# A change to a kernel

A Trainium2 kernel in raw Bass. Each change is traced through the code before it is run; then its result is given, and at the end why.

## The inputs

From the reference program:

~~~python
kernel_name = 'mk_gnn_resnorm_d1_gnn_r8_9e3543'
~~~

The reference program's inputs, by name, type and shape:

~~~text
x: float32 [384, 1024]
src: int32 [6144]
dst: int32 [6144]
edge_type_5: int32 [6144]
L0_gnn_edge_type_weights: float32 [4]
L0_gnn_wq: float32 [1024, 1024]
L0_gnn_bq: float32 [1024]
L0_gnn_wk: float32 [1024, 1024]
L0_gnn_bk: float32 [1024]
L0_gnn_wv: float32 [1024, 1024]
L0_gnn_bv: float32 [1024]
L0_gnn_wiq: float32 [1024, 1024]
L0_gnn_biq: float32 [1024]
L0_gnn_wik: float32 [1024, 1024]
L0_gnn_bik: float32 [1024]
L0_gnn_wiv: float32 [1024, 1024]
L0_gnn_biv: float32 [1024]
L0_gnn_wo: float32 [1024, 1024]
L0_gnn_bo: float32 [1024]
~~~

## The kernel

This version passes the check below. Parts that the changes do not touch are left out, as marked.

~~~python
from contextlib import ExitStack
import concourse.bass as bass
import numpy as np
from concourse import mybir
F32 = mybir.dt.float32
F32R = mybir.dt.float32r
BF16 = mybir.dt.bfloat16
FP16 = mybir.dt.float16
I32 = mybir.dt.int32
ACT = mybir.ActivationFunctionType
ALU = mybir.AluOpType
AX_X = mybir.AxisListType.X
ds = bass.ds
P = 128
N = 384
NT = N // P
F = 1024
KT = F // P
HEADS = 16
D = F // HEADS
PAIRS = HEADS // 2
HALF = 512
ETYPES = 4
LN_EPS = 1e-5
E = 6144
CHUNKS = E // P
# ... lines 27 to 34 stand in the diff
PAIR_TILE = IV_TILE + KT
WO_TILE = PAIR_TILE + 2 * PAIRS
TILES = WO_TILE + KT
LAST_TILES = TILES - RING
# ... lines 39 to 46 stand in the diff
OUT_PIECES = [[(6, HALVES[0]), (7, HALVES[1])], [(0, HALVES[0]), (1, HALVES[1])],
# ... lines 48 to 61 stand in the diff
        def sem(name):
            return ctx.enter_context(nc.semaphore(name))
# ... lines 64 to 74 left out
        EVEN_HIGH, EVEN_LOW, ODD_LOW, ODD_HIGH, ZERO, ODD_AGAIN = range(6)
        probs = sb("probs", [P, 2 * NT, N], F32)
        mask = sb("mask", [P, NT, N], F32)
        ident = sb("ident", [P, P], F32)
        res = sb("res", [P, NT, F], F32)
        row = sb("row", [P, F], F32)
# ... lines 81 to 84 left out
        std = sb("std", [P, NT], F32)
        rstd, shift = sb("rstd", [P, NT], F32), sb("shift", [P, NT], F32)
        v2_flat = v2[:, :, :].rearrange("p a b -> p (a b)")
        h_hi_flat, h_lo_flat = (h[:, :, :].rearrange("p b n -> p (b n)") for h in (h_hi, h_lo))
        def w_part(t, s, cols):
            if isinstance(t, int) and t >= LAST_TILES:
                place = slice((t - LAST_TILES) * F + cols.start, (t - LAST_TILES) * F + cols.stop)
                return h_hi_flat[:, place], h_lo_flat[:, place]
# ... lines 93 to 138 stand in the diff
        def pt_bank(a, g):
            if isinstance(a, int) and a == PAIRS - 1:
# ... lines 141 to 149 stand in the diff
            step = last - first
            return vp[:, par, :, :].rearrange("p n (z d) -> p n z d", z=6)[:, :, first:last + 1:step, :]
        raw_loaded = [sem(f"raw_loaded{s}") for s in range(RING)]
        x_loaded = [sem(f"x_loaded{s}") for s in range(KT)]
# ... lines 154 to 159 stand in the diff
        x_hi_done, x_lo_done = sem("x_hi_done"), sem("x_lo_done")
        w_hi_done, w_lo_dve, w_lo_pool = sem("w_hi_done"), sem("w_lo_dve"), sem("w_lo_pool")
        q_doubled = sem("q_doubled")
        first_half_hi, first_half_lo = sem("first_half_hi"), sem("first_half_lo")
        tile_done = sem("tile_done")
        acc_hi = sem("acc_hi")
        acc_free = sem("acc_free")
# ... lines 167 to 175 stand in the diff
        scores_seen = sem("scores_seen")
        scores_ready, masked, exp_done, probs_ready = (
            sem(n) for n in ("scores_ready", "masked", "exp_done", "probs_ready"))
        pt_ready, pt_hi_done, pt_lo_done, pv_done = (
            sem(n) for n in ("pt_ready", "pt_hi_done", "pt_lo_done", "pv_done"))
        half_done, sum_done = sem("half_done"), sem("sum_done")
# ... lines 182 to 186 left out
        dve_step = sem("dve_step")
        act_step = sem("act_step")
        pool_step = sem("pool_step")
        block = ctx.enter_context(nc.Block())
        @block.sync
        def _(sp):
            def first_tile(s):
# ... lines 194 to 232 stand in the diff
                        sp.wait_ge(out_act, 2 * n + h + 1)
                    else:
                        sp.wait_ge((out_dve, out_act)[h], (1, 2 * n + 1)[h])
                    sp.dma_start(out[n * P:(n + 1) * P, half], res[:, n, half]).then_inc(stored, 16)
# ... lines 237 to 254 stand in the diff
            def v_low(a, par):
                pool.wait_ge(vp_hi_done, a + 1)
                highs, lows = v_slots(par, EVEN_HIGH, ODD_HIGH), v_slots(par, EVEN_LOW, ODD_LOW)
# ... lines 258 to 262 left out
            def att_low(a):
                pool.wait_ge(att_hi_done, a + 1)
# ... lines 265 to 275 stand in the diff
                if not (isinstance(j, int) and j == 0):
# ... lines 277 to 294 left out
            for i in range(RING):
# ... lines 296 to 299 left out
                low_part(LAST_TILES + i, i)
        @block.scalar
# ... lines 302 to 309 stand in the diff
            def split(t, s, raws):
# ... lines 311 to 313 left out
            for k in range(KT):
                act.wait_ge(x_loaded[k], 16)
                nc.scalar.activation(x_hi[:, k, :], x_raw(k), ACT.Copy).then_inc(x_hi_done, 1)
            act.wait_ge(raw_loaded[1], 16)
# ... lines 318 to 323 stand in the diff
                    late = first and s < LEAD
# ... lines 325 to 327 left out
                    nc.scalar.activation(h_hi[:, ds(t, 1), :].rearrange("p a n -> p (a n)"), acc[s % 2][:, 0:N],
# ... lines 329 to 359 stand in the diff
                act.wait_ge(tile_done, t + 1)
                for h in range(2):
                    here = slice(h * D, (h + 1) * D)
                    ins = nc.scalar.activation((q_high, k_parts)[which][here, 2 * slot + h, :],
                                               acc[which][here, 0:N], ACT.Identity, bias=bcol[here, ds(u, 1)])
                ins.then_inc(acc_hi, 1)
# ... lines 366 to 452 left out
            for n in range(NT):
# ... lines 454 to 457 left out
                for half in HALVES if n < NT - 1 else HALVES[1:]:
                    nc.scalar.activation(res[:, n, half], res[:, n, half], ACT.Identity, bias=shift[:, n:n + 1],
                                         scale=rstd[:, n:n + 1]).then_inc(out_act, 1)
        @block.vector
        def _(dve):
            steps = [0, 0]
            def then_settle(ins):
                steps[1] += 1
                ins.then_inc(dve_step, 1)
# ... lines 467 to 483 stand in the diff
            low_part(0, 0)
            for k in range(KT):
                dve.wait_ge(x_hi_done, k + 1)
                nc.vector.tensor_tensor(x_lo[:, k, :], x_raw(k), x_hi[:, k, :].bitcast(F32),
                                        ALU.subtract).then_inc(x_lo_done, 1)
            half = HALVES[0]
            dve.wait_ge(first_half_hi, 1)
# ... lines 491 to 561 stand in the diff
                    out=h_lo[:, ds(t, 1), :].rearrange("p a n -> p (a n)"), in0=acc[s % 2][:, 0:N],
                    scalar=bcol[:, ds(t, 1)],
                    in1=h_hi[:, ds(t, 1), :].rearrange("p a n -> p (a n)").bitcast(F32),
                    op0=ALU.add, op1=ALU.subtract).then_inc(acc_free, 1)
# ... lines 566 to 601 stand in the diff
                assert steps[1] == STEPS_PER_GROUP
# ... lines 603 to 639 stand in the diff
                    if 2 * n + h < 5:
                        dve.wait_ge(v2_acc, 2 * n + h + 1)
                    else:
                        dve.wait_ge(tile_done, PAIR_TILE)
# ... lines 644 to 655 left out
            def add_halves(a, h):
                dve.wait_ge(half_done, 2 * a + (h + 1))
                if h == 0 and not (isinstance(a, int) and a == 0):
                    dve.wait_ge(att_lo_done, a)
                here = slice(h * D, (h + 1) * D)
                nc.vector.tensor_tensor(att_sum[here, :], out_bank[h][here, 0:N], att_half[here, :], ALU.add)\
                    .then_inc(sum_done, 1)
# ... lines 663 to 668 left out
            def normalise(a, tiles):
# ... lines 670 to 672 left out
                for i in tiles:
                    nc.vector.tensor_scalar(probs[:, i, :], probs[:, i, :], row_inv[:, i:i + 1], None,
                                            ALU.mult).then_inc(probs_ready, 1)
            def pt_low(a, groups):
                for g in groups:
                    dve.wait_ge(pt_hi_done, 2 * NT * a + (g + 1))
                    nc.vector.tensor_tensor(pt_lo[:, g % 3, :], pt_bank(a, g)[:, 0:N],
# ... lines 680 to 702 stand in the diff
                pt_low(a, (3,))
            def step(j, par):
                t = PAIR_TILE + 2 * j
# ... lines 706 to 712 stand in the diff
                else:
                    evacuate_pair(L1_TILES + 2 * j, par, 0)
# ... lines 715 to 721 stand in the diff
            before = steps[0] + steps[1]
            with dve.Fori(1, PAIRS // 2) as jj:
                new_part(2 * SOFTMAX_STEPS * jj + (before - 2 * SOFTMAX_STEPS))
                step(2 * jj, 0)
                step(2 * jj + 1, 1)
# ... lines 727 to 742 stand in the diff
                    part = res[:, n, cols]
                    dve.wait_ge(y_ready, 2 * n + i + 1)
                    then_settle(nc.vector.tensor_tensor(part, bank[b][:, 0:cols.stop - cols.start], part, ALU.add))
                    ins = nc.vector.bn_stats(stats[:, n, 6 * i:6 * i + 6], part)
# ... lines 747 to 754 left out
            nc.vector.tensor_scalar(left, left, mean_var[:, n, 0:1], rstd[:, n:n + 1],
# ... lines 756 to 764 stand in the diff
                pe.matmul(out_ps, w_hi[:, s, cols], moving_lo, start=False, stop=False)
                return pe.matmul(out_ps, w_lo[:, s, cols], moving_hi, start=False, stop=(k == KT - 1))
            def by_nodes(pieces, t, left_hi, left_lo, start, stop):
                last = []
                for i, (left, which) in enumerate(((left_hi, 0), (left_hi, 1), (left_lo, 0))):
                    for b, cols in pieces:
                        ins = pe.matmul(bank[b][:, 0:cols.stop - cols.start], left,
                                        w_part(t, t % RING, cols)[which],
                                        start=(start and i == 0), stop=(stop and i == 2))
# ... lines 774 to 798 stand in the diff
                    by_halves = first and s == 1
# ... lines 800 to 803 left out
                    pe.wait_ge(acc_free, t + 1)
                    for k in range(KT):
                        if first and s == 0:
                            pe.wait_ge(x_lo_done, k + 1)
                        if by_halves and k == KT // 2:
# ... lines 809 to 818 stand in the diff
            for k in range(KT):
                t = IV_TILE + k
                tile_ready(t)
                if k == 0:
                    pe.wait_ge(acc_free, L1_TILES + 1)
# ... lines 824 to 831 stand in the diff
                    if k == KT - 1:
                        last[0].then_inc(v2_acc, 1)
# ... lines 834 to 843 stand in the diff
                    pe.wait_ge(q_doubled, 2 * a + 2)
# ... lines 845 to 860 left out
            def values(a, par, g):
# ... lines 862 to 876 left out
                else:
                    product(high, pt_lo)
                    ins = product(both, pt_hi, stop=True)
                ins.then_inc(pv_done, 1)
            def step(j, par):
                start = isinstance(j, int) and j < 1
                more = not (isinstance(j, int) and j < 2)
# ... lines 884 to 890 stand in the diff
                                         h_lo[:, which * KT + k, :])
                        if k == KT - 1:
                            ins.then_inc(tile_done, 1)
# ... lines 894 to 911 left out
            with pe.Fori(1, PAIRS // 2) as jj:
                step(2 * jj, 0)
# ... lines 914 to 920 stand in the diff
                                k == 0, k == KT - 1)
            a = PAIRS - 1
            left, right = slice(0, 1), slice(1, 2)
            pe.wait_ge(acc_free, L1_TILES + 1 + 2 * PAIRS)
# ... lines 925 to 969 left out
def kernel(x, src, dst, edge_type_5, L0_gnn_edge_type_weights, L0_gnn_wq, L0_gnn_bq, L0_gnn_wk, L0_gnn_bk,
# ... lines 971 to 981 left out
                              by_in(L0_gnn_wo)])
# ... lines 983 to 989 stand in the diff
        "weights": weights,
# ... lines 991 to 997 left out
    nc = _bacc.Bacc("TRN2", target_bir_lowering=False, num_devices=1)
# ... lines 999 to 1006 stand in the diff
~~~

## The check

Each version is built for the chip and then run in the instruction-level simulator with its race detector on. The run must end, and the outputs must be finite and agree with the reference within bounds. A version can fail by a data race, a semaphore race, a deadlock, NaN or inf, wrong values, a read of memory that it has not written, or a refusal by the build. The simulator fills memory that was never written with NaN and refuses most reads of bytes that still belong to an earlier tile.

## Change 1, to the kernel above

~~~diff
--- before.py
+++ after.py
@@ -27,8 +27,9 @@
 GC = 8
 GROUPS = CHUNKS // GC
 GE = GC * P
-PACK = 8
-DH = N // PACK
+WC = 4
+WINDOWS = CHUNKS // WC
+BEYOND = float(1 << 18)
 RING = 4
 L1_TILES = 3 * KT
 IV_TILE = L1_TILES
@@ -39,8 +40,8 @@
 SCORE_PLACES = (3, 4, 5)
 TRANSPOSES_FROM, VALUES_FROM = 2, 5
 LEAD = 2
-POOL_COLS = 832
-FIRST_TILES, FIRST_COLS = LEAD + RING, 448
+FIRST_COLS = 448
+SHARED_TILES = 2
 WARM_UP = 16
 HALVES = (slice(0, HALF), slice(HALF, F))
 V2_PIECES = [[(2 * n + h, HALVES[h]) for h in range(2)] for n in range(NT)]
@@ -48,14 +49,10 @@
               [(2, HALVES[0]), (3, slice(HALF, F - HALF // 2)), (4, slice(F - HALF // 2, F))]]
 NEG = -3.0e38
 SCALE = 1.0 / 8.0
-BITS = slice(0, DH)
-CODES = slice(DH, 2 * DH)
 def pool_cols(t):
-    if isinstance(t, int) and t == 1:
-        return slice(HALF, HALF + HALF // 2)
-    return slice(0, FIRST_COLS if isinstance(t, int) and t < FIRST_TILES else POOL_COLS)
+    return slice(HALF, HALF + HALF // 2) if t else slice(0, FIRST_COLS)
 def gnn_layer(nc, x_t, x_rows, weights, bias_cols, bias_rows, edge_weights, edge_cols, edge_rows,
-              key_rows, src_rows, out):
+              key_rows, mask_cells, out):
     with ExitStack() as ctx:
         def sb(name, shape, dt):
             return ctx.enter_context(nc.sbuf_tensor(name, shape, dt))
@@ -93,46 +90,21 @@
             return w_hi[:, s, cols], w_lo[:, s, cols]
         def x_raw(k):
             return v2_flat[:, N * k:N * (k + 1)]
-        v2_16 = v2_flat.bitcast(BF16)
-        node_hot = v2_16[:, 0:NT * GE].rearrange("p (t e) -> p t e", t=NT)
-        edge_hot = v2_16[:, NT * GE:2 * NT * GE].rearrange("p (c s) -> p c s", c=GC)
         keyb = probs[:, :, :].rearrange("p a b -> p (a b)")[:, 0:2 * GE].rearrange("p (s e) -> p s e", s=2)
         res_flat = res[:, :, :].rearrange("p a b -> p (a b)")
-        srcb = res_flat[:, 0:GE].bitcast(FP16).rearrange("p (s e) -> p s e", s=2)
-        later = res_flat[:, GE:GE + GE // 2].bitcast(BF16)
-        sel, picked = (res_flat[:, GE + GE // 2 + i * N:GE + GE // 2 + (i + 1) * N].rearrange("p (c d) -> p c d", c=GC)
-                       for i in range(2))
+        later = res_flat[:, 0:WC * P // 2].bitcast(BF16)
+        unread = res_flat[:, GE:2 * GE].bitcast(mybir.dt.uint8).rearrange("p (s e) -> p s e", s=8)
         ec = sb("ec", [P, 3, CHUNKS], I32)
         er = sb("er", [CHUNKS, 2, P], I32)
         er_key = sb("er_key", [CHUNKS, P], F32)
-        er_src = sb("er_src", [CHUNKS, P], FP16)
-        src_neg, key = (sb(n, [P, CHUNKS], F32) for n in ("src_neg", "key"))
-        dhi, dlo3, bit, one_i, code_i, packed_i = (
-            sb(n, [P, CHUNKS], I32) for n in ("dhi", "dlo3", "bit", "one_i", "code_i", "packed_i"))
-        dlo = sb("dlo", [P, CHUNKS], I32)
-        four = sb("four", [P, CHUNKS], F32)
-        bitf, codef = sb("bitf", [P, CHUNKS], F32), sb("codef", [P, CHUNKS], F32)
-        iota_i = sb("iota_i", [P, N], I32)
-        iota_h = sb("iota_h", [P, N], FP16)
-        unread = res_flat[:, 3 * GE - 3 * GE // 4:3 * GE].bitcast(mybir.dt.uint8).rearrange("p (s e) -> p s e", s=3)
-        node_i = sb("node_i", [P, NT], I32)
-        node_f = sb("node_f", [P, NT], F32)
-        mov = sb("mov", [P, GC, 2 * DH], BF16)
-        table = sb("table", [P, NT, 2 * DH], F32)
-        table_bits = sb("table_bits", [P, NT, DH], BF16)
-        n_later = sb("n_later", [P, GC], F32)
-        occ_i, hit = sb("occ_i", [P, GC], I32), sb("hit", [P, GC], I32)
-        lose, win_bit, win_code = (sb(n, [P, GC], F32) for n in ("lose", "win_bit", "win_code"))
+        key = sb("key", [P, CHUNKS], F32)
+        cell = sb("cell", [P, CHUNKS], I32)
+        cell_value, one_value = sb("cell_value", [P, CHUNKS], F32), sb("one_value", [P, 5, CHUNKS], F32)
+        n_later = sb("n_later", [P, CHUNKS], F32)
         ew, ew_abs, ew_exp, ew_ln, ew_pos, soft = (
             sb(n, [P, ETYPES], F32) for n in ("ew", "ew_abs", "ew_exp", "ew_ln", "ew_pos", "soft"))
-        tab_i = sb("tab_i", [P, NT, DH], I32)
-        ident4 = sb("ident4", [P, P], F32)
-        diag = picked.rearrange("p c d -> p (c d)").rearrange("p (t n) -> p t n", t=NT)
-        att_half = iota_i[:, :].bitcast(F32)
-        att_sum = mov[:, :, :].rearrange("p c d -> p (c d)").bitcast(F32)
-        field = probs[:, 0:NT, :].bitcast(I32).rearrange("p t (d r) -> p t d r", r=PACK)
-        pick1 = probs[:, 0:NT, :]
-        codes = probs[:, NT:2 * NT, :]
+        zeros = sb("zeros", [P, P], F32)
+        att_half, att_sum = (sb(n, [P, N], F32)[:, :] for n in ("att_half", "att_sum"))
         bank = [ctx.enter_context(nc.psum_tensor(f"bank{i}", [P, HALF], F32)) for i in range(8)]
         acc = bank[6:8]
         score_bank = [bank[i] for i in (0, 1, 2, 3, 0, 1)]
@@ -141,9 +113,6 @@
                 return bank[(2, 3)[g % 2]]
             return bank[(0, 2, 3)[g % 3]]
         out_bank = [bank[i] for i in (4, 5)]
-        gather_ps = bank[5][:, 0:GC * DH].rearrange("p (c d) -> p c d", c=GC)
-        scatter_ps, last_scatter_ps = (b[:, 0:NT * 2 * DH].rearrange("p (t d) -> p t d", t=NT)
-                                       for b in (bank[4], acc[1]))
         def v_pair(a):
             return v2[:, :, ds(a * P, P)].rearrange("p n (h d) -> p n h d", h=2)
         def v_slots(par, first, last):
@@ -154,6 +123,10 @@
         small_loaded = sem("small_loaded")
         edges_loaded = sem("edges_loaded")
         scratch_stored = sem("scratch_stored")
+        table_made, table_filled = sem("table_made"), sem("table_filled")
+        values_ready = sem("values_ready")
+        cells_ready, cells_stored = sem("cells_ready"), sem("cells_stored")
+        mask_loaded = sem("mask_loaded")
         rows_loaded = sem("rows_loaded")
         res_loaded = sem("res_loaded")
         biv_loaded, bo_loaded = sem("biv_loaded"), sem("bo_loaded")
@@ -167,9 +140,6 @@
         consts = sem("consts")
         consts_dve = sem("consts_dve")
         edge_prep = sem("edge_prep")
-        node_hot_ready, edge_hot_ready, mov_ready, table_ready = (
-            sem(n) for n in ("node_hot_ready", "edge_hot_ready", "mov_ready", "table_ready"))
-        gathered, scattered = sem("gathered"), sem("scattered")
         softplus_ln = sem("softplus_ln")
         v2_acc, v2_ready = sem("v2_acc"), sem("v2_ready")
         vp_hi_done, vp_done = sem("vp_hi_done"), sem("vp_done")
@@ -194,39 +164,43 @@
                 sp.dma_start(w_raw[:, s, :], weights[s, :, :]).then_inc(raw_loaded[s], 16)
             def load_tile(t, s):
                 sp.wait_ge(w_hi_done, t - RING + 1)
-                sp.wait_ge(w_lo_dve, t - RING + 1)
-                sp.wait_ge(w_lo_pool, t - RING + 1)
+                if t - RING >= PAIR_TILE:
+                    sp.wait_ge(w_lo_pool, t - RING + 1 - PAIR_TILE + SHARED_TILES)
+                else:
+                    sp.wait_ge(w_lo_dve, t - RING + 1)
+                    if t < RING + SHARED_TILES:
+                        sp.wait_ge(w_lo_pool, t - RING + 1)
                 sp.dma_start(w_raw[:, s, :], weights[ds(t, 1), :, :].rearrange("a p n -> (a p) n"))\
                   .then_inc(raw_loaded[s], 16)
             def load_rows(g, slot):
                 sp.dma_start(keyb[:, slot, :], key_rows[ds(g, 1), :].to_broadcast([P, GE]))\
-                  .then_inc(rows_loaded, 16)
-                sp.dma_start(srcb[:, slot, :], src_rows[ds(g, 1), :].to_broadcast([P, GE]))\
                   .then_inc(rows_loaded, 16)
             first_tile(0)
             for k in range(KT):
                 sp.dma_start(x_raw(k), x_t[:, k, :]).then_inc(x_loaded[k], 16)
             first_tile(1)
             sp.dma_start(bcol[:, :], bias_cols).then_inc(small_loaded, 16)
-            sp.dma_start(ew[:, :], edge_weights.to_broadcast([P, ETYPES])).then_inc(small_loaded, 16)
             sp.wait_ge(edge_prep, 1)
             sp.dma_start(key_rows.rearrange("g (c e) -> (g c) e", e=P), er_key[:, :]).then_inc(scratch_stored, 16)
-            sp.dma_start(src_rows.rearrange("g (c e) -> (g c) e", e=P), er_src[:, :]).then_inc(scratch_stored, 16)
             first_tile(2)
-            sp.wait_ge(scratch_stored, 32)
+            sp.wait_ge(scratch_stored, 16)
             load_rows(0, 0)
             first_tile(3)
-            with sp.Fori(1, GROUPS) as g:
-                for s in range(RING):
-                    load_tile(RING * g + s, s)
-                    if s == 1:
-                        sp.wait_ge(rows_loaded, 32 * g)
-                        sp.wait_ge(mov_ready, g)
-                        load_rows(g, ds(g % 2, 1))
-            sp.dma_start(row[:, :], bias_rows[0:1, :].to_broadcast([P, F])).then_inc(biv_loaded, 16)
-            with sp.Fori(GROUPS, TILES // RING) as g:
-                for s in range(RING):
-                    load_tile(RING * g + s, s)
+            for s in range(RING):
+                load_tile(RING + s, s)
+            load_rows(1, 1)
+            sp.wait_ge(table_made, 1)
+            sp.dma_start(mask_cells.rearrange("(t p n) a -> p t (n a)", t=NT, p=P), mask[:, :, :])\
+              .then_inc(table_filled, 16)
+            for t in range(2 * RING, TILES):
+                load_tile(t, t % RING)
+                g, s = divmod(t, RING)
+                if s == 1 and g < GROUPS:
+                    sp.wait_ge(rows_loaded, 16 * g)
+                    sp.wait_ge(cells_ready, g - 1)
+                    load_rows(g, g % 2)
+                if t == RING * GROUPS - 1:
+                    sp.dma_start(row[:, :], bias_rows[0:1, :].to_broadcast([P, F])).then_inc(biv_loaded, 16)
             for n in range(NT):
                 for h, half in enumerate(HALVES):
                     if n < NT - 1:
@@ -237,18 +211,16 @@
             sp.wait_ge(stored, 16 * 2 * NT)
         @block.gpsimd
         def _(pool):
-            nc.gpsimd.iota(iota_i[:, :], pattern=[[1, N]], base=0, channel_multiplier=0).then_inc(consts, 1)
-            nc.gpsimd.iota(node_i[:, :], pattern=[[P, NT]], base=0, channel_multiplier=1).then_inc(consts, 1)
             nc.gpsimd.memset(later[:, :], 1.0).then_inc(pool_step, 1)
             nc.gpsimd.memset(ident[:, :], 0.0).then_inc(pool_step, 1)
             pool.wait_ge(pool_step, 2)
             nc.gpsimd.affine_select(out=later[:, :], in_=later[:, :], compare_op=ALU.is_gt, fill=0.0, base=0,
-                                    pattern=[[1, GE]], channel_multiplier=-1).then_inc(consts, 1)
+                                    pattern=[[1, WC * P]], channel_multiplier=-1).then_inc(consts, 1)
             nc.gpsimd.affine_select(out=ident[:, :], in_=ident[:, :], compare_op=ALU.not_equal, fill=1.0, base=0,
                                     pattern=[[1, P]], channel_multiplier=-1).then_inc(consts, 1)
             def low_part(t, s):
                 pool.wait_ge(w_hi_done, t + 1)
-                cols = pool_cols(t)
+                cols = pool_cols(t) if isinstance(t, int) and t < SHARED_TILES else slice(0, F)
                 hi, lo = w_part(t, s, cols)
                 nc.gpsimd.tensor_tensor(lo, w_raw[:, s, cols], hi.bitcast(F32), ALU.subtract)\
                     .then_inc(w_lo_pool, 1)
@@ -265,11 +237,25 @@
                 nc.gpsimd.tensor_tensor(att_lo[:, ds(a, 1), :].rearrange("p a n -> p (a n)"), att_sum,
                                         att_hi[:, ds(a, 1), :].rearrange("p a n -> p (a n)").bitcast(F32),
                                         ALU.subtract).then_inc(att_lo_done, 1)
-            for t in range(FIRST_TILES):
+            for t in range(SHARED_TILES):
+                low_part(t, t)
+            pool.wait_ge(table_filled, 16)
+            pool.wait_ge(values_ready, 1)
+            for w in range(WINDOWS):
+                if w % (GC // WC) == 0:
+                    pool.wait_ge(cells_ready, w // (GC // WC) + 1)
+                if w:
+                    pool.wait_ge(cells_stored, 16 * WC * w)
+                for c in range(WC * w, WC * (w + 1)):
+                    nc.gpsimd.indirect_dma_start(
+                        out=mask_cells, out_offset=bass.IndirectOffsetOnAxis(ap=cell[:, c:c + 1], axis=0),
+                        in_=cell_value[:, c:c + 1], in_offset=None, bounds_check=N * N - 1, oob_is_err=False)\
+                        .then_inc(cells_stored, 16)
+            pool.wait_ge(cells_stored, 16 * CHUNKS)
+            pool.dma_start(mask[:, :, :], mask_cells.rearrange("(t p n) a -> p t (n a)", t=NT, p=P))\
+                .then_inc(mask_loaded, 16)
+            for t in range(PAIR_TILE, PAIR_TILE + LEAD):
                 low_part(t, t % RING)
-            with pool.Fori(1, PAIR_TILE // RING) as g:
-                for s in range(RING):
-                    low_part(RING * g + (s + LEAD), (s + LEAD) % RING)
             def step(j, par):
                 t = PAIR_TILE + 2 * j
                 s0 = (2 * par + LEAD) % RING
@@ -302,8 +288,9 @@
         def _(act):
             act.dma_start(er[:, :, :], edge_rows).then_inc(edges_loaded, 16)
             act.dma_start(ec[:, :, :], edge_cols).then_inc(edges_loaded, 16)
+            act.dma_start(ew[:, :], edge_weights.to_broadcast([P, ETYPES])).then_inc(small_loaded, 16)
             act.wait_ge(consts_dve, 1)
-            nc.scalar.activation(std[:, 0:1], ident4[:, 0:1], ACT.Copy)
+            nc.scalar.activation(std[:, 0:1], zeros[:, 0:1], ACT.Copy)
             def high_part(t, s, raws):
                 act.wait_ge(raw_loaded[s], 16 * raws)
                 nc.scalar.activation(w_part(t, s, slice(0, F))[0], w_raw[:, s, :], ACT.Copy).then_inc(w_hi_done, 1)
@@ -318,6 +305,11 @@
             for half, done in zip(HALVES, (first_half_hi, w_hi_done)):
                 nc.scalar.activation(w_hi[:, 1, half], w_raw[:, 1, half], ACT.Copy).then_inc(done, 1)
             act.wait_ge(small_loaded, 32)
+            nc.scalar.activation(ew_abs[:, :], ew[:, :], ACT.Abs).then_inc(act_step, 1)
+            act.wait_ge(act_step, 1)
+            nc.scalar.activation(ew_exp[:, :], ew_abs[:, :], ACT.Exp, scale=-1.0).then_inc(act_step, 1)
+            act.wait_ge(act_step, 2)
+            nc.scalar.activation(ew_ln[:, :], ew_exp[:, :], ACT.Ln, bias=1.0).then_inc(softplus_ln, 1)
             def group(g, first=False):
                 for s in range(RING):
                     t = RING * g + s
@@ -329,31 +321,9 @@
                                          ACT.Identity, bias=bcol[:, ds(t, 1)]).then_inc(acc_hi, 1)
                     if late:
                         high_part(t + LEAD, s + LEAD, 1)
-                    if s == 1:
-                        if first:
-                            act.wait_ge(x_lo_done, KT)
-                            act.wait_ge(consts_dve, 2)
-                        else:
-                            act.wait_ge(scattered, g)
-                    if s in (1, 2):
-                        for c in range(GC // 2 * (s - 1), GC // 2 * s):
-                            ins = nc.scalar.activation(edge_hot[:, c, :], iota_h[:, :], ACT.Square,
-                                                       bias=src_neg[:, ds(GC * g + c, 1)])
-                        ins.then_inc(act_step, 1)
-                    if s == 3:
-                        for c in range(2):
-                            act.wait_ge(act_step, 2 * g + 2)
-                            part = edge_hot[:, GC // 2 * c:GC // 2 * (c + 1), :]
-                            ins = nc.scalar.activation(part, part, ACT.Relu, bias=1.0, scale=-1.0)
-                        ins.then_inc(edge_hot_ready, 1)
             group(0, first=True)
             with act.Fori(1, GROUPS) as g:
                 group(g)
-            nc.scalar.activation(ew_abs[:, :], ew[:, :], ACT.Abs).then_inc(act_step, 1)
-            act.wait_ge(act_step, 2 * GROUPS + 1)
-            nc.scalar.activation(ew_exp[:, :], ew_abs[:, :], ACT.Exp, scale=-1.0).then_inc(act_step, 1)
-            act.wait_ge(act_step, 2 * GROUPS + 2)
-            nc.scalar.activation(ew_ln[:, :], ew_exp[:, :], ACT.Ln, bias=1.0).then_inc(softplus_ln, 1)
             for t in range(IV_TILE, PAIR_TILE):
                 split(t + LEAD, (t + LEAD) % RING, (t + LEAD) // RING + 1)
             def evacuate(t, u, slot, which):
@@ -467,17 +437,15 @@
                 dve.wait_ge(dve_step, steps[0] + steps[1])
             def new_part(before):
                 steps[0], steps[1] = before, 0
-            nc.vector.memset(ident4[:, :], 0.0).then_inc(consts_dve, 1)
+            nc.vector.memset(zeros[:, :], 0.0).then_inc(consts_dve, 1)
             nc.vector.memset(vp[:, :, :, ZERO * D:(ZERO + 1) * D].bitcast(F32), 0.0).then_inc(acc_free, 2)
-            nc.vector.memset(table[:, :, :], 0.0).then_inc(gathered, 1)
-            nc.vector.memset(one_i[:, :], 1).then_inc(mov_ready, 1)
+            nc.vector.memset(mask[:, :, :], NEG)
             dve.wait_ge(edges_loaded, 32)
-            then_settle(nc.vector.tensor_copy(er_src[:, :], er[:, 0, :]))
             nc.vector.scalar_tensor_tensor(out=er_key[:, :], in0=er[:, 0, :], scalar=float(N), in1=er[:, 1, :],
                                            op0=ALU.mult, op1=ALU.add).then_inc(edge_prep, 1)
             def low_part(t, s):
                 dve.wait_ge(w_hi_done, t + 1)
-                cols = slice(pool_cols(t).stop, F)
+                cols = slice(pool_cols(t).stop, F) if isinstance(t, int) and t < SHARED_TILES else slice(0, F)
                 hi, lo = w_part(t, s, cols)
                 nc.vector.tensor_tensor(lo, w_raw[:, s, cols], hi.bitcast(F32), ALU.subtract)\
                     .then_inc(w_lo_dve, 1)
@@ -491,71 +459,46 @@
             nc.vector.tensor_tensor(w_lo[:, 1, half], w_raw[:, 1, half], w_hi[:, 1, half].bitcast(F32),
                                     ALU.subtract).then_inc(first_half_lo, 1)
             low_part(1, 1)
-            src_i, dst_i, typ_i = ec[:, 0, :], ec[:, 1, :], ec[:, 2, :]
-            nc.vector.tensor_scalar(src_neg[:, :], src_i, -1.0, None, ALU.mult)
-            nc.vector.scalar_tensor_tensor(out=key[:, :], in0=src_i, scalar=float(N), in1=dst_i,
-                                           op0=ALU.mult, op1=ALU.add)
-            nc.vector.tensor_scalar(dhi[:, :], dst_i, 3, None, ALU.logical_shift_right)
-            nc.vector.tensor_scalar(four[:, :], typ_i, 0.0, float(ETYPES), ALU.is_equal, ALU.mult)
-            then_settle(nc.vector.tensor_scalar(dlo[:, :], dst_i, PACK - 1, None, ALU.bitwise_and))
-            nc.vector.tensor_tensor(bit[:, :], one_i[:, :], dlo[:, :], ALU.logical_shift_left)
-            nc.vector.tensor_tensor(code_i[:, :], four[:, :], typ_i, ALU.add)
-            then_settle(nc.vector.tensor_scalar(dlo3[:, :], dlo[:, :], 3.0, None, ALU.mult))
-            then_settle(nc.vector.tensor_tensor(packed_i[:, :], code_i[:, :], dlo3[:, :], ALU.logical_shift_left))
-            nc.vector.tensor_copy(bitf[:, :], bit[:, :])
-            nc.vector.tensor_copy(codef[:, :], packed_i[:, :])
-            dve.wait_ge(consts, 4)
-            nc.vector.tensor_copy(iota_h[:, :], iota_i[:, :]).then_inc(consts_dve, 1)
-            then_settle(nc.vector.tensor_copy(node_f[:, :], node_i[:, :]))
-            def one_hots_by_node(g, slot, first=False):
-                dve.wait_ge(rows_loaded, 32 * g + 32)
-                if not first:
-                    dve.wait_ge(gathered, g)
-                    for t in range(NT):
-                        ins = nc.vector.tensor_scalar(node_hot[:, t, :],
-                                                      srcb[:, slot, :].rearrange("p a e -> p (a e)"),
-                                                      node_f[:, t:t + 1], None, ALU.is_equal)
-                    ins.then_inc(node_hot_ready, 1)
-                    dve.wait_ge(mov_ready, g + 1)
-                nc.vector.tensor_tensor(sel[:, :, :], iota_i[:, None, 0:DH].to_broadcast([P, GC, DH]),
-                                        dhi[:, ds(GC * g, GC)].unsqueeze(2).to_broadcast([P, GC, DH]),
-                                        ALU.is_equal)
+            dve.wait_ge(consts, 2)
+            then_settle(nc.vector.scalar_tensor_tensor(out=key[:, :], in0=ec[:, 0, :], scalar=float(N),
+                                                       in1=ec[:, 1, :], op0=ALU.mult, op1=ALU.add))
+            def value_table():
+                then_settle(nc.vector.tensor_scalar(ew_pos[:, :], ew[:, :], 0.0, None, ALU.max))
+                dve.wait_ge(softplus_ln, 1)
+                then_settle(nc.vector.tensor_tensor(soft[:, :], ew_ln[:, :], ew_pos[:, :], ALU.add))
+                then_settle(nc.vector.tensor_scalar(soft[:, :], soft[:, :], 1.0 / SCALE, None, ALU.mult))
+                for t in range(NT):
+                    block_t = mask[:, t, t * P:(t + 1) * P]
+                    ins = nc.vector.tensor_scalar(block_t, ident[:, :], 0.0, NEG, ALU.is_equal, ALU.mult)
+                then_settle(ins)
+                for t in range(NT):
+                    block_t = mask[:, t, t * P:(t + 1) * P]
+                    ins = nc.vector.scalar_tensor_tensor(out=block_t, in0=ident[:, :],
+                                                         scalar=soft[:, ETYPES - 1:ETYPES], in1=block_t,
+                                                         op0=ALU.mult, op1=ALU.add)
+                ins.then_inc(table_made, 1)
+                for c in range(ETYPES + 1):
+                    w = (c - 1) % ETYPES
+                    ins = nc.vector.tensor_scalar(one_value[:, c, :], ec[:, 2, :], float(c), soft[:, w:w + 1],
+                                                  ALU.is_equal, ALU.mult)
+                then_settle(ins)
+                nc.vector.reduce_sum(cell_value[:, :], one_value[:, :, :].rearrange("p v c -> p c v"), axis=AX_X)\
+                    .then_inc(values_ready, 1)
             def count_later(g, slot, chunks):
                 for c in chunks:
-                    n = GE - P * c
-                    dve.wait_ge(dve_step, steps[0] + steps[1] - 2)
+                    n = P * (WC - c % WC)
+                    nc.vector.scalar_tensor_tensor(
+                        out=unread[:, c, 0:n],
+                        in0=keyb[:, slot, P * c:P * c + n].rearrange("p a e -> p (a e)"),
+                        scalar=key[:, ds(GC * g + c, 1)], in1=later[:, 0:n],
+                        op0=ALU.is_equal, op1=ALU.mult, accum_out=n_later[:, ds(GC * g + c, 1)]).then_inc(dve_step, 1)
                     steps[1] += 1
-                    nc.vector.scalar_tensor_tensor(
-                        out=unread[:, c % 3, 0:n], in0=keyb[:, slot, P * c:GE].rearrange("p a e -> p (a e)"),
-                        scalar=key[:, ds(GC * g + c, 1)], in1=later[:, 0:n],
-                        op0=ALU.is_equal, op1=ALU.mult, accum_out=n_later[:, c:c + 1]).then_inc(dve_step, 1)
-            def choose(g, first=False):
+            def choose_cells(g):
                 mine = ds(GC * g, GC)
-                lost = n_later
-                if first:
-                    dve.wait_ge(dve_step, steps[0] + steps[1])
-                else:
-                    dve.wait_ge(gathered, g + 1)
-                    then_settle(nc.vector.tensor_tensor(picked[:, :, :], gather_ps, sel[:, :, :], ALU.mult))
-                    with nc.allow_low_precision(reason="one term of each sum counts, an integer below 256"):
-                        then_settle(nc.vector.reduce_sum(occ_i[:, :], picked[:, :, :], axis=AX_X))
-                    then_settle(nc.vector.tensor_tensor(hit[:, :], occ_i[:, :], bit[:, mine], ALU.bitwise_and))
-                    lost = lose
-                    then_settle(nc.vector.tensor_tensor(lost[:, :], hit[:, :], n_later[:, :], ALU.add))
-                nc.vector.scalar_tensor_tensor(out=win_bit[:, :], in0=lost[:, :], scalar=0.0, in1=bitf[:, mine],
-                                               op0=ALU.is_equal, op1=ALU.mult)
-                then_settle(nc.vector.scalar_tensor_tensor(out=win_code[:, :], in0=lost[:, :], scalar=0.0,
-                                                           in1=codef[:, mine], op0=ALU.is_equal, op1=ALU.mult))
-                nc.vector.tensor_tensor(mov[:, :, BITS], sel[:, :, :],
-                                        win_bit[:, :].unsqueeze(2).to_broadcast([P, GC, DH]), ALU.mult)
-                nc.vector.tensor_tensor(mov[:, :, CODES], sel[:, :, :],
-                                        win_code[:, :].unsqueeze(2).to_broadcast([P, GC, DH]), ALU.mult)\
-                    .then_inc(mov_ready, 1)
-            def add_to_table(g, sums, cols=slice(0, 2 * DH)):
-                dve.wait_ge(scattered, g)
-                then_settle(nc.vector.tensor_tensor(table[:, :, cols], sums[:, :, cols], table[:, :, cols],
-                                                    ALU.add))
-                nc.vector.tensor_copy(table_bits[:, :, :], table[:, :, BITS]).then_inc(table_ready, 1)
+                dve.wait_ge(dve_step, steps[0] + steps[1])
+                nc.vector.scalar_tensor_tensor(out=cell[:, mine], in0=n_later[:, mine], scalar=BEYOND,
+                                               in1=key[:, mine], op0=ALU.mult, op1=ALU.add)\
+                    .then_inc(cells_ready, 1)
             def evacuate(t, s):
                 dve.wait_ge(acc_hi, t + 1)
                 nc.vector.scalar_tensor_tensor(
@@ -566,36 +509,20 @@
             dve.wait_ge(small_loaded, 32)
             def group(g, slot, first=False):
                 t = RING * g
-                if first:
-                    evacuate(t, 0)
-                    low_part(t + LEAD, 2)
-                    one_hots_by_node(g, slot, first)
-                    count_later(g, slot, range(0, 1))
-                else:
-                    one_hots_by_node(g, slot)
-                    low_part(t + LEAD, 2)
-                    count_later(g, slot, range(0, 1))
-                    evacuate(t, 0)
-                    add_to_table(g, scatter_ps)
-                if first:
-                    evacuate(t + 1, 1)
-                low_part(t + LEAD + 1, 3)
-                count_later(g, slot, range(1, 3))
-                if not first:
-                    evacuate(t + 1, 1)
-                count_later(g, slot, range(3, 5))
-                low_part(t + LEAD + 2, 0)
-                if first:
-                    evacuate(t + 2, 2)
-                count_later(g, slot, range(5, GC))
-                if not first:
-                    evacuate(t + 2, 2)
-                choose(g, first)
-                low_part(t + LEAD + 3, 1)
-                evacuate(t + 3, 3)
+                for s in range(RING):
+                    low_part(t + LEAD + s, (LEAD + s) % RING)
+                    if s == 0:
+                        dve.wait_ge(rows_loaded, 16 * g + 16)
+                    if not first:
+                        count_later(g, slot, range(2 * s, 2 * s + 1))
+                    evacuate(t + s, s)
+                    if first and s == 1:
+                        value_table()
+                    count_later(g, slot, range(2 * s, 2 * s + 2) if first else range(2 * s + 1, 2 * s + 2))
+                choose_cells(g)
             group(0, ds(0, 1), first=True)
             before = steps[1]
-            STEPS_PER_GROUP = 6 + GC
+            STEPS_PER_GROUP = GC
             with dve.Fori(1, GROUPS) as g:
                 new_part(STEPS_PER_GROUP * g + (before - STEPS_PER_GROUP))
                 group(g, ds(g % 2, 1))
@@ -603,37 +530,8 @@
             new_part(STEPS_PER_GROUP * (GROUPS - 1) + before)
             def lows(t):
                 low_part(t + LEAD, (t + LEAD) % RING)
-            lows(IV_TILE)
-            lows(IV_TILE + 1)
-            add_to_table(GROUPS, last_scatter_ps, CODES)
-            then_settle(nc.vector.tensor_copy(tab_i[:, :, :], table[:, :, CODES]))
-            for r in range(PACK):
-                ins = nc.vector.tensor_scalar(field[:, :, :, r], tab_i[:, :, :], 3 * r, PACK - 1,
-                                              ALU.logical_shift_right, ALU.bitwise_and)
-            then_settle(ins)
-            then_settle(nc.vector.tensor_copy(codes, field[:, :, :, :].rearrange("p t d r -> p t (d r)")))
-            then_settle(nc.vector.tensor_scalar(ident4[:, :], ident[:, :], float(ETYPES), None, ALU.mult))
-            for t in range(NT):
-                ins = nc.vector.scalar_tensor_tensor(out=diag[:, t, :], in0=codes[:, t, t * P:(t + 1) * P],
-                                                     scalar=0.0, in1=ident4[:, :], op0=ALU.is_equal,
-                                                     op1=ALU.mult)
-            then_settle(ins)
-            for t in range(NT):
-                block_t = codes[:, t, t * P:(t + 1) * P]
-                ins = nc.vector.tensor_tensor(block_t, block_t, diag[:, t, :], ALU.add)
-            then_settle(ins)
-            lows(IV_TILE + 2)
-            then_settle(nc.vector.tensor_scalar(ew_pos[:, :], ew[:, :], 0.0, None, ALU.max))
-            dve.wait_ge(softplus_ln, 1)
-            then_settle(nc.vector.tensor_tensor(soft[:, :], ew_ln[:, :], ew_pos[:, :], ALU.add))
-            then_settle(nc.vector.tensor_scalar(soft[:, :], soft[:, :], 1.0 / SCALE, None, ALU.mult))
-            then_settle(nc.vector.tensor_scalar(mask[:, :, :], codes, 0.0, NEG, ALU.is_equal, ALU.mult))
-            for c in range(ETYPES):
-                then_settle(nc.vector.tensor_scalar(pick1, codes, float(c + 1), soft[:, c:c + 1],
-                                                    ALU.is_equal, ALU.mult))
-                then_settle(nc.vector.tensor_tensor(mask[:, :, :], mask[:, :, :], pick1, ALU.add))
-                lows(IV_TILE + 3 + c)
-            lows(IV_TILE + 7)
+            for t in range(IV_TILE, PAIR_TILE - LEAD):
+                lows(t)
             dve.wait_ge(biv_loaded, 16)
             for n in range(NT):
                 for h in range(2):
@@ -680,23 +578,21 @@
                                             pt_hi[:, g % 3, :].bitcast(F32), ALU.subtract)\
                         .then_inc(pt_lo_done, 1)
             def attention(a, u=None, par=None):
-                if not (isinstance(a, int) and a == 0):
+                if isinstance(a, int) and a == 0:
+                    dve.wait_ge(mask_loaded, 16)
+                else:
                     dve.wait_ge(pt_ready, 2 * NT * a)
                 for i in range(5):
                     mask_scores(a, i)
                 normalise(a, (0, 2))
                 normalise(a, (4,))
                 mask_scores(a, 5)
-                if u is None:
-                    low_part(WO_TILE + 3, 3)
                 normalise(a, (1, 3))
                 pt_low(a, (0,))
                 normalise(a, (5,))
                 pt_low(a, (1,))
                 if not (isinstance(a, int) and a == 0):
                     add_halves(a - 1, 1)
-                if u is None:
-                    low_part(LAST_TILES, 0)
                 pt_low(a, (2,))
                 if u is not None:
                     evacuate_pair(u, par, 0)
@@ -706,7 +602,6 @@
                 a = j - 1
                 s0 = (2 * par + LEAD) % RING
                 attend = not (isinstance(j, int) and j < 1)
-                low_part(t + LEAD, s0)
                 if attend:
                     attention(a, L1_TILES + 2 * j, par)
                     pt_low(a, (4, 5))
@@ -715,7 +610,6 @@
                 evacuate_pair(L1_TILES + 1 + 2 * j, par, 1)
                 if attend:
                     add_halves(a, 0)
-                low_part(t + LEAD + 1, s0 + 1)
             SOFTMAX_STEPS = 4
             step(0, 0)
             step(1, 1)
@@ -727,16 +621,11 @@
                 assert steps[1] == 2 * SOFTMAX_STEPS
             new_part(before + 2 * SOFTMAX_STEPS * (PAIRS // 2 - 1))
             a = PAIRS - 1
-            low_part(WO_TILE + 2, 2)
             attention(a)
-            for i in range(1, RING):
-                if i == 2:
-                    pt_low(a, (4,))
-                    add_halves(a, 0)
-                    pt_low(a, (5,))
-                if i == 3:
-                    add_halves(a, 1)
-                low_part(LAST_TILES + i, i)
+            pt_low(a, (4,))
+            add_halves(a, 0)
+            pt_low(a, (5,))
+            add_halves(a, 1)
             dve.wait_ge(res_ready, NT)
             for n in range(NT):
                 for i, (b, cols) in enumerate(OUT_PIECES[n]):
@@ -756,9 +645,13 @@
                                     ALU.subtract, ALU.mult).then_inc(out_dve, 1)
         @block.tensor
         def _(pe):
-            def tile_ready(t):
-                pe.wait_ge(w_lo_dve, t + 1)
-                pe.wait_ge(w_lo_pool, t + 1)
+            def tile_ready(t, pair_tile=False):
+                if pair_tile:
+                    pe.wait_ge(w_lo_pool, t + 1 - PAIR_TILE + SHARED_TILES)
+                else:
+                    pe.wait_ge(w_lo_dve, t + 1)
+                    if isinstance(t, int) and t < SHARED_TILES:
+                        pe.wait_ge(w_lo_pool, t + 1)
             def by_outputs(out_ps, s, k, moving_hi, moving_lo):
                 cols = slice(k * P, (k + 1) * P)
                 pe.matmul(out_ps, w_hi[:, s, cols], moving_hi, start=(k == 0), stop=False)
@@ -774,25 +667,9 @@
                         if i == 2:
                             last.append(ins)
                 return last
-            def gather(g):
-                pe.wait_ge(table_ready, g)
-                pe.wait_ge(node_hot_ready, g)
-                for c in range(GC):
-                    for t in range(NT):
-                        ins = pe.matmul(gather_ps[:, c, :], node_hot[:, t, c * P:(c + 1) * P], table_bits[:, t, :],
-                                        start=(t == 0), stop=(t == NT - 1))
-                ins.then_inc(gathered, 1)
-            def scatter(g, sums, cols=slice(0, 2 * DH)):
-                pe.wait_ge(edge_hot_ready, g)
-                pe.wait_ge(mov_ready, g + 1)
-                for t in range(NT):
-                    for c in range(GC):
-                        ins = pe.matmul(sums[:, t, cols], edge_hot[:, c, t * P:(t + 1) * P], mov[:, c, cols],
-                                        start=(c == 0), stop=(c == GC - 1))
-                ins.then_inc(scattered, 1)
             pe.wait_ge(consts_dve, 1)
             for i in range(WARM_UP):
-                pe.matmul(acc[0][:, 0:P], ident4[:, :], ident4[:, :], start=True, stop=True)
+                pe.matmul(acc[0][:, 0:P], zeros[:, :], zeros[:, :], start=True, stop=True)
             def group(g, first=False):
                 for s in range(RING):
                     t = RING * g + s
@@ -809,10 +686,6 @@
                             tile_ready(t)
                         ins = by_outputs(acc[s % 2][:, 0:N], s, k, x_hi[:, k, :], x_lo[:, k, :])
                     ins.then_inc(tile_done, 1)
-                    if s == 0 and not first:
-                        scatter(g, scatter_ps)
-                    if s == 1 and not first:
-                        gather(g)
             group(0, first=True)
             with pe.Fori(1, GROUPS) as g:
                 group(g)
@@ -824,8 +697,6 @@
                 if k == KT - 1:
                     pe.wait_ge(acc_free, L1_TILES + 2)
                 for n in range(NT):
-                    if k == 0 and n == 2:
-                        pe.wait_ge(mov_ready, GROUPS + 1)
                     cols = slice(n * P, (n + 1) * P)
                     last = by_nodes(V2_PIECES[n], t, h_hi[:, V0 + k, cols], h_lo[:, V0 + k, cols],
                                     k == 0, k == KT - 1)
@@ -834,10 +705,6 @@
                         if n < NT - 1:
                             last[1].then_inc(v2_acc, 1)
                 last[1].then_inc(tile_done, 1)
-                if k == 0:
-                    pe.wait_ge(acc_free, L1_TILES + 2)
-                    scatter(GROUPS, last_scatter_ps, CODES)
-            pe.wait_ge(table_ready, GROUPS)
             def scores(a, par, b):
                 q = slice(b * P, (b + 1) * P)
                 if b == 0:
@@ -884,7 +751,7 @@
                 a = j - 1
                 t = PAIR_TILE + 2 * j
                 for which in range(2):
-                    tile_ready(t + which)
+                    tile_ready(t + which, pair_tile=True)
                     pe.wait_ge(acc_free, L1_TILES + 2 * j + (which + 1))
                     for k in range(KT):
                         ins = by_outputs(acc[which][:, 0:N], 2 * par + which, k, h_hi[:, which * KT + k, :],
@@ -914,7 +781,7 @@
                 step(2 * jj + 1, 1)
             def project(n, k, pieces=slice(None)):
                 if n == 0:
-                    tile_ready(WO_TILE + k)
+                    tile_ready(WO_TILE + k, pair_tile=True)
                     pe.wait_ge(att_lo_done, k + 1)
                 cols = slice(n * P, (n + 1) * P)
                 return by_nodes(OUT_PIECES[n][pieces], WO_TILE + k, att_hi[:, k, cols], att_lo[:, k, cols],
@@ -983,7 +850,7 @@
     flat = [np.asarray(b).reshape(KT, P) for b in (L0_gnn_bq, L0_gnn_bk, L0_gnn_bv)]
     pair_b = np.stack([np.asarray(b).reshape(KT, P) for b in (L0_gnn_biq, L0_gnn_bik)], axis=1).reshape(-1, P)
     edges = np.stack([np.asarray(e) for e in (src, dst, edge_type_5)])
-    edges = edges.reshape(3, GROUPS, GC, P)[:, ::-1].reshape(3, CHUNKS, P)
+    edges = edges.reshape(3, CHUNKS, P)
     arrays = {
         "x_t": x.T.reshape(KT, P, N).transpose(1, 0, 2),
         "x_rows": x.reshape(NT, P, F).transpose(1, 0, 2),
@@ -999,8 +866,8 @@
     args = [nc.dram_tensor(n, v.shape, mybir.dt.from_np(v.dtype), kind="ExternalInput").ap()
             for n, v in arrays.items()]
     key_rows = nc.dram_tensor("key_rows", (GROUPS, GE), F32, kind="Internal").ap()
-    src_rows = nc.dram_tensor("src_rows", (GROUPS, GE), FP16, kind="Internal").ap()
+    mask_cells = nc.dram_tensor("mask_cells", (N * N, 1), F32, kind="Internal").ap()
     out = nc.dram_tensor("out", _OUT, F32, kind="ExternalOutput").ap()
-    gnn_layer(nc, *args, key_rows, src_rows, out)
+    gnn_layer(nc, *args, key_rows, mask_cells, out)
     r = _run(nc, [arrays], core_ids=[0])
     return r.results[0]["out"]
~~~

### Trace

1. The hunks, in the diff's order.
- Constants: `WC = 4` gives WINDOWS = 12; `BEYOND` = 262144; `SHARED_TILES = 2`.
- `pool_cols` now serves tiles 0 and 1 only.
- Buffers: one-hots, table, `mov` and iotas go. `cell`, `cell_value`, `one_value`, `zeros`, `att_half` and `att_sum` are new. `later` has 512 columns, `unread` 8 slots.
- PSUM: gather and scatter views of banks 4, 5 and 7 go.
- Semaphores: six new ones, six old ones removed.
- SP: new ring waits, unrolled loads, the `mask_cells` fill.
- Pool: fewer early tiles, 48 indirect scatters, a mask reload, then tiles 32 and 33.
- ACT: `ew` load and softplus move early; one-hots go.
- DVE: mask memset, `value_table`, windowed counting, `choose_cells`; no pair-tile low parts.
- PE: split `tile_ready`, no gather or scatter.
- Host: chunks in natural order, `mask_cells` in DRAM.

2. Sizes. `later` is `res_flat[:, 0:256]` as BF16, 512 columns. `unread` is 1024 fp32 = 4096 bytes = 8 x 512. `n = P * (WC - c % WC)` is at most 512; for c=7 it is 128, ending at column 1024 of `keyb`. All fit. New SBUF (3072 bytes for the att pair, 960 for `one_value`, a few 192s) is less than what leaves (iotas 2304, `mov` 1536, `table` 1152, about ten 192s, `tab_i`, `table_bits`).

3. Does the low-part split cover each tile once? DVE: tiles 0 and 1, groups 0 to 5 give 2..25, `range(IV_TILE, PAIR_TILE - LEAD)` = 24..29 gives 26..31. So `w_lo_dve` ends at 32. Pool: tiles 0 and 1, then 32 and 33, then `step` and the tail. For tile 32, `t + 1 - PAIR_TILE + SHARED_TILES` = 3, pool's third increment. SP loading tile 36 waits for 3 too. Tile 5 waits for `w_lo_pool` 2, tile 6 only for the DVE. Consistent. Pool's calls for 34..51 are partly in left-out lines; the printed ones end with `LAST_TILES + i`, 52..55.

4. Can group 0 deadlock? SP blocks on `table_made` before tile 8. The DVE reaches `value_table` after `evacuate(1)`, which needs tiles 0 and 1 and ACT. Before it come low parts 2 and 3, both from first loads. `softplus_ln` comes before ACT's `group(0)` and needs `small_loaded` 32: bcol from SP, ew from ACT. ACT needs tile 8 only in group 1 at s=2. The wait closes.

5. Rows. Does `load_rows(1, 1)`, without a wait on `rows_loaded`, let its partial counts meet the DVE's wait for 16? The DMA page of the Trainium skill warns that two DMAs in flight can fill one count. SP first passes `load_tile(7, 3)`, which waits for `w_lo_dve` 4. That increment is `low_part(3)` at s=1, after the DVE passed `rows_loaded` 16 at s=0. So load 1 is issued after load 0 has landed and been observed. For g=2 at t=9: `rows_loaded` 32, `cells_ready` 1, so slot 0's group 0 is finished. For g=5 at t=21: 80 and 4, so group 3 is finished. Safe.

6. DVE counts. Group 0 leaves `before`; the loop uses 8g + before - 8, so g=1 starts at `before`. Each later group has four pairs of counts, 8 steps, matching the assertion. `choose_cells` waits for all eight accumulator outputs. `key` is settled before use, and `later` and `ident` are covered by `consts` 2, which pool's two affine selects reach. Slots of `unread` are distinct within a group and settled between groups.

7. The mask table. The memset carries no increment; does the fill DMA read it unfinished? Later DVE instructions are settled several times before `table_made`, on the DVE, whose queue is strict FIFO. Block writes are settled between the two passes: the diagonal becomes 0 + soft[3], elsewhere NEG + 0. `table_made` is on the last of three. SP reads after it.

8. Values. c=0 gives w = 3, c=1 gives 0, c=4 gives 3. The old code mapped type 0 to code 4, hence `soft[3]`, so this agrees. All five products are settled before `reduce_sum`, whose output is fp32. An absent diagonal got code 4 before; it keeps `soft[3]` now. An edge on the diagonal overwrites it, as the old nonzero code did.

9. Duplicates. The DMA page of the Trainium skill says a repeated destination within one scatter lands one writer. Row p of chunk c counts equal keys at e > p through the window's end. Chunk 0 sees 512 keys, chunk 3 128. A loser gets at least 262144, above the bound 147455, and is dropped by `oob_is_err=False`. The maximum key 147455 is exact in fp32; rounding of large losers cannot bring them in bounds. Valid cells are therefore unique over the window's four scatters. Natural chunk order makes later edges win; the old code ran groups in reverse with an occupancy test, the same winner.

10. Scatter ordering. At w=1 the wait is `cells_stored` 64, all four complete; at w=11 it is 704; the reload waits 768. Each is the full sum of issued increments, so no partial mixture meets it. The fill is observed through `table_filled` 16. Values come through `values_ready`, cells through `cells_ready` w//2+1, up to 6. Four scatters in one window are unordered but write disjoint elements. Would a detector that takes the whole `mask_cells` pattern as written object? The Trainium skill does not say; actual bytes do not overlap.

11. Layout. Cell src*384+dst, viewed `(t p n) a -> p t (n a)`, puts src on partition and dst on the column, as the old scatter did. The reload writes `mask` after the fill's read ended, and `attention(0)` waits for `mask_loaded` 16 before its first mask read. Offsets are int32 [P,1], data fp32 [P,1], issued from GpSimd: legal.

12. Removed waits. PE no longer waits for `mov_ready` or `table_ready`; those guarded banks 4, 5 and 7 against table reads that are gone. V2 pieces use banks 0..5, with no other remaining user before them. Pair tiles wait for `acc_free` 25 and 26. Ident reaches PE through the DVE, which waited on `consts` before `probs_ready`. `act_step` now totals 2 before the left-out parts; whether those wait on it cannot be seen, nor can the residual load's guard for `res`.

13. Late low parts. Pool now writes all columns of `w_lo` and of `h_lo` for tiles 52..55. It waits on `w_hi_done`, and other waits in left-out lines already covered columns 0:832 of the same tiles. PE waits for `w_lo_pool` through `pair_tile=True` at both consumers. The DVE's tail loses only its own low parts; its `pt_low` and `add_halves` order stays.

14. Weighing: no printed line gives a certain fault. The riskiest new access is the four concurrent scatters into `mask_cells`; the `n_later * BEYOND` term closes it by element, with full-count waits between windows. What remains is a coarse race check or a left-out wait. The forecast is a pass.

Verdict before the run: it passes the check (chance of passing: 75 in 100).

### Result

The version passed the check. It also gave the right result on a Trainium2 chip.

## Why change 1 passed

A near version failed with a data race:

~~~text
RaceCondition: Single-core race (core 0)
WRITE(n_later) without proper synchronization with prior op READ(n_later) which is DVE instruction #48, but this WRITE is only synchronized with DVE instructions through #47.
Prior Instruction I-1202 : DVE TensorScalarPtr wait:S[dve_step]>=14 out=[dt.int32@cell_set:[[48, 128], [1, 8]]] in=[dt.float32@n_later_set:[[8, 128], [1, 8]], 262144, dt.float32@key_set:[[48, 128], [1, 8]]] op0=AluOpType.mult reverse0=False op1=AluOpType.add reverse1=False apply_transpose=False is_tensor_scalar_addr=False is_scalar_tensor_tensor=True is_tensor_tensor_scan=False negate_second_output=False  update:S[cells_ready]++1
[cut]
~~~

From that version to this one:

~~~diff
--- before.py
+++ after.py
@@ -101,5 +101,5 @@
         cell = sb("cell", [P, CHUNKS], I32)
         cell_value, one_value = sb("cell_value", [P, CHUNKS], F32), sb("one_value", [P, 5, CHUNKS], F32)
-        n_later = sb("n_later", [P, GC], F32)
+        n_later = sb("n_later", [P, CHUNKS], F32)
         ew, ew_abs, ew_exp, ew_ln, ew_pos, soft = (
             sb(n, [P, ETYPES], F32) for n in ("ew", "ew_abs", "ew_exp", "ew_ln", "ew_pos", "soft"))
@@ -492,10 +492,10 @@
                         in0=keyb[:, slot, P * c:P * c + n].rearrange("p a e -> p (a e)"),
                         scalar=key[:, ds(GC * g + c, 1)], in1=later[:, 0:n],
-                        op0=ALU.is_equal, op1=ALU.mult, accum_out=n_later[:, c:c + 1]).then_inc(dve_step, 1)
+                        op0=ALU.is_equal, op1=ALU.mult, accum_out=n_later[:, ds(GC * g + c, 1)]).then_inc(dve_step, 1)
                     steps[1] += 1
             def choose_cells(g):
                 mine = ds(GC * g, GC)
                 dve.wait_ge(dve_step, steps[0] + steps[1])
-                nc.vector.scalar_tensor_tensor(out=cell[:, mine], in0=n_later[:, :], scalar=BEYOND,
+                nc.vector.scalar_tensor_tensor(out=cell[:, mine], in0=n_later[:, mine], scalar=BEYOND,
                                                in1=key[:, mine], op0=ALU.mult, op1=ALU.add)\
                     .then_inc(cells_ready, 1)
~~~

The easiest break was reuse of `n_later` across groups. `choose_cells(g)` reads the counts and increments only `cells_ready`. The next group's `count_later` writes counts with `accum_out`, and no DVE wait on `cells_ready` stands between; its only own-engine wait is on `dve_step`, which that read never raises.

Now `n_later` is `[P, CHUNKS]` and both sides index by group: `accum_out=n_later[:, ds(GC * g + c, 1)]` and `in0=n_later[:, mine]`. Group 1 writes columns 8 to 15 while group 0's read covers 0 to 7; the last group uses 40 to 47. No column is written twice, so no wait is needed.

The near version kept `[P, GC]` and wrote `n_later[:, c:c + 1]`. Its message names the read, the `cells_ready` instruction I-1202 with `wait:S[dve_step]>=14`, as DVE #48, while the write is synchronized only through #47. The writer's id is cut; it is likely the next group's first `count_later`. The rule, in line with the message, is that a DVE write after an earlier DVE instruction's read of the same bytes needs a wait that covers the read, or an explicit drain, between them.

The old kernel also reused eight columns, but `choose` settled after its reads: `then_settle` on `lost` or on `win_code` raised and waited for `dve_step`.

The trace in hindsight. No single step decided it: step 6 came nearest, tracing the `dve_step` counts, the wait for all eight accumulator outputs and the slots of `unread`, but it never asked whether the next group's counts overwrite columns that `choose_cells` still reads. That is the risk the near version met, so the pass was forecast without closing it.

Step 10 left open whether four scatters over the whole `mask_cells` pattern would be reported; this run reported nothing. Steps 3 and 12 rested partly on left-out lines (Pool's tiles 34 to 51, later `act_step` waits, the guard on the `res` load); the run showed no fault there, and the chip run gave the right result.

To carry over. When settled steps between a DVE reader and the next loop trip's DVE writer are removed, check each reused scratch column for a wait that covers the reader, or for indexing that makes every trip's columns distinct.
